# A change to a kernel

A Trainium2 kernel in raw Bass. Each change is traced through the code before it is run; then its result is given, and at the end why.

## The inputs

From the reference program:

~~~python
kernel_name = 'mk_sandwich_d1_jaxref_r8_631e5f'
~~~

The reference program's inputs, by name, type and shape:

~~~text
L0_attn_x: float32 [4, 512, 256]
L0_attn_Wq1: float32 [256, 128]
L0_attn_Wq2: float32 [128, 512]
L0_attn_Wk1: float32 [256, 128]
L0_attn_Wk2: float32 [128, 512]
L0_attn_Wv: float32 [256, 512]
L0_attn_Wo: float32 [512, 256]
L0_attn_norm_w: float32 [512]
L0_ffn_W1: float32 [6, 1024, 256]
L0_ffn_B1: float32 [6, 1024]
L0_ffn_W2: float32 [6, 256, 1024]
L0_ffn_B2: float32 [6, 256]
L0_ffn_LN_G: float32 [5, 256]
L0_ffn_LN_B: float32 [5, 256]
~~~

## The kernel

This version passes the check below. Parts that the changes do not touch are left out, as marked.

~~~python
import numpy as np
import concourse.bass as bass
from concourse import mybir
from contextlib import ExitStack
NT = 4
NB = 6
SPIN = 15
TAIL = 2
TOK = 512
TAIL = 2
LAG = 3
RING = 4
EARLY = 2
XR = 4
HR = 4
SR = 2
EPS_LN = 1e-5
EPS_RMS = 1e-6
A_AT = [0.0, 20.4, 55.5, 91.9]
A_LONG = [22.0, 31.5, 43.7, 43.1]
F_AT = 50.01
W_AT = 10.46
F_MIX = 5.97
F_STEP = 2.62
LASTS = {"sync": 0.45, "scalar": 0.62, "vector": 0.68, "gpsimd": 1.3, "tensor": 1.52,
         "_st": 0.41, "_mv": 0.16, "_nm": 0.6, "_rs": 1.05, "_ve": 0.22, "_ng": 0.22, "_nb": 0.22, "ms": 0.16,
         "turn": 0.6, "turned": 0.6, "zk": 0.84, "zq": 0.84, "rms": 0.6, "proj": 1.6, "ua": 1.07, "u": 0.62,
         "t1": 0.6, "t2": 0.72, "a": 0.73, "scan": 1.28, "olo": 0.8, "o": 0.68, "ssum": 1.36,
         "f_rs": 0.75, "f_nm": 0.41, "x1": 0.8, "ghi": 0.7, "gf": 0.66,
         "wp_hi": 1.06, "wv_hi": 1.06, "wo_hi": 1.06, "wq1_hi": 0.42, "wk1_hi": 0.42,
         "wp_lo": 1.45, "wq2_lo": 1.45, "wk2_lo": 1.45, "wv_lo": 2.4, "wo_lo": 2.4, "wq1_lo": 0.42, "wk1_lo": 0.8,
         "wo_scaled": 1.9, "wo_sum": 1.15, "wo_mean": 0.16, "bias": 0.23, "nw": 0.22,
         "sum1": 1.45, "sum2": 1.45, "mu": 0.27, "va": 0.27, "vae": 0.16, "rsd": 2.92, "nn": 0.74, "y": 0.74,
         "ft": 0.38, "inj": 1.9, "end": 1.6, "fin0": 0.41, "fin1": 0.75,
         "mhalf": 0.1, "quarter": 0.1, "half": 0.1, "one": 0.06, "warm": 2.9, "idle_in": 0.53, "spin": 5.7}
FREE = {"sync": 0.0, "scalar": 0.11, "vector": 0.09, "gpsimd": 0.05, "tensor": 0.16}
HOP = 0.07
LAND = 2.1
RATE = 2.4e5
def arrange(queues, ring_free, slot_free, moved):
    todo = {e: sorted(q, key=lambda o: (o[0], o[1])) for e, q in queues.items()}
    order = {e: [] for e in queues}
    clock = {e: 0.0 for e in queues}
    ends, issued = {}, set()
    banks, bank_of, prior = [None] * (RING + EARLY), {}, {}
    shut = set()
    slots, slot_of = [None] * XR, {}
    wire = 0.0
    def kept(who):
        if who[0] != "mm1":
            return shut
        last = who[1] == 4 * NB - 1
        return shut | set(range(RING - 2 if last else RING, RING + EARLY))
    def lasts(e, done):
        if done is None:
            return LASTS[e] if e != "gpsimd" else 0.69
        return LASTS.get(done[0], LASTS.get(done[0][-3:], LASTS[e]))
    def free(places, freed_by, but=()):
        found = None
        for i, who in enumerate(places):
            if i in but:
                continue
            if who is None:
                at = 0.0
            elif freed_by[who] in ends:
                at = ends[freed_by[who]] + HOP
            else:
                continue
# ... lines 69 to 71 left out
    def start(e, o):
        t = clock[e]
        for w in o[2]:
            if w[0] == "after":
                if w[1] not in issued:
                    return None
            elif w[0] == "ring":
                f = free(banks, ring_free, kept(w[1]))
                if f is None:
                    return None
                t = max(t, f[0])
                if w[1][0] == "turn" and w[1][1:3] not in slot_of:
                    f = free(slots, slot_free)
                    if f is None:
                        return None
# ... lines 87 to 89 left out
            elif w[0] == "give":
                f = free(slots, slot_free)
                if f is None:
                    return None
                t = max(t, f[0])
            elif w[0] == "claim":
                f = free(banks[w[1]:w[1] + 1], ring_free)
                if f is None:
                    return None
                t = max(t, f[0])
            elif w in ends:
                t = max(t, ends[w] + HOP)
# ... lines 102 to 104 left out
    while any(todo.values()):
# ... lines 106 to 141 left out
        if done:
            issued.add(done)
            ends[done] = t + spent
            if done in moved:
                wire = max(wire, t + spent) + moved[done] / RATE
                ends[done] = wire + LAND
        todo[e].remove(o)
        order[e].append(o)
    return order, bank_of, slot_of, prior
def f_key(g):
    return F_AT + F_MIX * min(g, 16) + F_STEP * max(g - 16, 0)
def sandwich(nc, x, wq1, wk1, wq2, wk2, wv, wo, nw, w1, b1, w2, b2, lng, lnb, ident_in, out):
    f32 = mybir.dt.float32
    f32r = mybir.dt.float32r
    ALU = mybir.AluOpType
    ACT = mybir.ActivationFunctionType
    ctx = ExitStack()
    with ctx:
        def sb(name, shape, dt=f32):
            return ctx.enter_context(nc.sbuf_tensor(name, shape, dt))
        X = sb("X", [128, NT, 4, 256])
        R = sb("R", [128, NT, 4, 256])
        XH = sb("XH", [128, XR, 2, TOK], f32r)
        XL = sb("XL", [128, XR, 2, TOK], f32r)
        WH = sb("WH", [128, 2, 4096], f32r)
        WL = sb("WL", [128, 2, 4096], f32r)
        STG = sb("STG", [128, SR, 1024])
        HH = sb("HH", [128, HR, TOK], f32r)
        HL = sb("HL", [128, HR, TOK], f32r)
        BS = sb("BS", [128, NB * 2])
        LG = sb("LG", [128, NB * 2 - 2])
        LB = sb("LB", [128, NB * 2 - 2])
        SA = sb("SA", [128, TOK])
        TB = sb("TB", [128, TOK])
        MB = sb("MB", [128, 2, TOK])
# ... lines 177 to 180 left out
        MU = sb("MU", [128, 16])
        VS = sb("VS", [128, 16])
        VN = sb("VN", [128, 16])
        RN = sb("RN", [128, 16])
        FB = sb("FB", [128, TOK])
        AB = sb("AB", [128, 2, TOK])
        KB = sb("KB", [128, 2, TOK])
        QB = sb("QB", [128, 4, TOK])
        SB = sb("SB", [128, 4, TOK])
        UH = sb("UH", [128, 2, TOK], f32r)
        UL = sb("UL", [128, 2, TOK], f32r)
        OH = sb("OH", [128, 2, TOK], f32r)
        OL = sb("OL", [128, 2, TOK], f32r)
        B1 = sb("B1", [128, NB * 8])
        NW = sb("NW", [128, 4])
        ID = sb("ID", [128, 128])
        ONE = sb("ONE", [128, 1])
        WARM = sb("WARM", [128, 1])
        QU = sb("QU", [128, 1])
        MH = sb("MH", [128, 16])
        ST = sb("ST", [128, NT, 4, 6])
        MV = sb("MV", [128, NT, 4, 2])
        VE = sb("VE", [128, NT, 4])
        RS = sb("RS", [128, NT, 4])
        MS = sb("MS", [128, NT, 4])
        NM = sb("NM", [128, NT, 4])
        NBS = sb("NBS", [128, NT, 4])
        HALF = sb("HALF", [128, 1])
        BK = [ctx.enter_context(nc.psum_tensor(f"BK{i}", [128, TOK], f32)) for i in range(8)]
        PA = [BK[6], BK[7]]
        ACC = [[BK[4], BK[5]], [BK[6], BK[7]]]
        SUMS = nc.dram_tensor("sums", (4 * NB, 2, 128, 16), f32, kind="Internal").ap()
        queues = {e: [] for e in ("sync", "scalar", "vector", "gpsimd", "tensor")}
        sems, place = {}, {}
        ring_free, slot_free = {}, {}
        bank_of, slot_of, moved = {}, {}, {}
        def op(engine, key, waits, emit, done=None, step=1):
            queues[engine].append((key, len(queues[engine]), waits, emit, done, step))
        def product(key, waits, emit, done, freed):
            ring_free[done] = freed
            op("tensor", key, [*waits, ("ring", done)], lambda e: emit(e, bank_of[done]), done)
        def load(key, dst, src, name, waits=(), engine="sync"):
            moved[name] = 4 * int(np.prod(dst.shape))
            op(engine, key, waits, lambda e: e.dma_start(dst, src), name, 16)
        AW = {"q1": 0, "k1": 256, "q2": 512, "k2": 1024, "v": 1536, "o": 2560}
        raw = {"q1": R[:, 3, 0, :], "k1": R[:, 3, 1, :],
# ... lines 227 to 232 left out
        for c in range(4):
            load(-100 + c, X[:, 0, c, :], x[0][:, c, :], (f"ldx0{c}",),
                 engine="sync" if c % 2 == 0 else "scalar")
        for w, key in (("q1", -97), ("k1", -96), ("q2", -93), ("k2", -92), ("v", -91)):
            load(key, raw[w], srcs[w], ("ldw_" + w,))
        load(-95, ID[:, :], ident_in, ("ldid",))
        for t in range(1, NT):
            load(-80 + t, X[:, t, :, :], x[t], (f"ldx{t}",))
        load(-85, NW[:, :], nw, ("ldnw",))
        load(-84, raw["o"], srcs["o"], ("ldw_o",))
        load(-70, B1[:, :], b1, ("ldb1",))
        load(-69, BS[:, :], b2, ("ldb2",))
        load(-68, LG[:, :], lng, ("ldlg",))
        load(-67, LB[:, :], lnb, ("ldlb",))
        op("vector", -100, [], lambda e: e.memset(ONE[:, :], 1.0), ("one",))
        op("gpsimd", -100, [], lambda e: e.memset(MH[:, :], -0.5), ("mhalf",))
# ... lines 249 to 252 left out
        def spin(e):
            for i in range(SPIN):
                r = e.matmul(PA[1][:, :], OH[:, 0, 0:128], OH[:, 0, :], start=True, stop=True)
            return r
        op("tensor", -100, [("idle_in",)], spin, ("spin",))
        op("scalar", -96.5, [("one",)], lambda e: e.activation(WARM[:, :], ONE[:, :], ACT.Gelu), ("warm",))
        def split(key, src, hi, lo, name, ready, hi_waits=(), lo_waits=(), lo_engine="gpsimd"):
            op("scalar", key, [*ready, *hi_waits],
               lambda e: e.activation(hi, src, ACT.Copy), (name + "_hi",))
            op(lo_engine, key + 0.5, [(name + "_hi",), *ready, *lo_waits],
               lambda e: e.tensor_tensor(lo, src, hi.bitcast(f32), ALU.subtract), (name + "_lo",))
        for w, key in (("q1", -60), ("k1", -59), ("q2", -12.6), ("k2", -12.4), ("v", -12.2)):
            a, early = AW[w], w in ("q1", "k1")
            split(key, raw[w], WH[:, 1, a:a + size[w]], WL[:, 1, a:a + size[w]], "w" + w, [("ldw_" + w,)],
                  hi_waits=[("after", ("xhi", "l1", 0, 1))] if w == "v" else [],
                  lo_waits=[("f_nm", c) for c in range(4)], lo_engine="vector" if early else "gpsimd")
        op("gpsimd", -2, [("ldw_o",), ("nw",)],
# ... lines 270 to 274 left out
        def piece(p):
            b, i = (p - 1) // 4, (p - 1) % 4
            src = (w1 if i < 2 else w2)[b][:, (i % 2) * 1024:(i % 2) * 1024 + 1024]
            return b, i, src, 1024 * i
        for p in range(1, 1 + 4 * NB):
# ... lines 280 to 307 left out
        op("gpsimd", 5.0, [("ldb2",), ("ldlb",)],
           lambda e: e.tensor_tensor(BS[:, 2:], BS[:, 2:], LB[:, :], ALU.add), ("bias",))
        def feat(t, k):
            return R[:, t, :, k * 128:(k + 1) * 128]
        def by_chunk(ap):
            return ap.rearrange("p (c m) -> p c m", c=4)
        def stats(key, name, t, src, ready, gap=0.0):
            for c in range(4):
                op("vector", key + gap * c, [w for w in ready(c)],
# ... lines 317 to 333 left out
            op("gpsimd", key + gap * 4 + 0.7, [(name + "_rs", t), (name + "_ng", t)],
               lambda e: e.tensor_tensor(NBS[:, t, :], NM[:, t, :], RS[:, t, :], ALU.mult), (name + "_nb", t))
        def norm(key, name, t, dst, src, gap=0.0, extra=()):
            for c in range(4):
                op("scalar", key + gap * c, [(name + "_nb", t), (name + "_rs", t), *extra],
                   lambda e, c=c: e.activation(dst[:, c, :], src(c), ACT.Identity, bias=NBS[:, t, c:c + 1],
                                               scale=RS[:, t, c:c + 1]),
                   (name + "_nm", t, c))
        def first_norm(K, src, ready):
            for c in range(4):
                op("vector", K + 0.4 * c, ready(c), lambda e, c=c: e.bn_stats(ST[:, 0, c, :], src(c)), ("f_st", c))
# ... lines 345 to 358 left out
            for k in range(2):
                def tr(e, bank, cs, k=k):
                    for c in cs:
                        m = e.transpose(bank[:, c * 128:(c + 1) * 128], R[:, 0, c, k * 128:(k + 1) * 128], ID[:, :])
                    return m
# ... lines 364 to 371 left out
                op("vector", K + 7 + 0.1 * k, [("xhi", "l1", 0, k), ("slot", "l1", 0)],
                   lambda e, k=k, ev=ev: e.tensor_tensor(XL[:, slot_of["l1", 0], k, :], bank_of[ev][:, :],
                                                         XH[:, slot_of["l1", 0], k, :].bitcast(f32), ALU.subtract),
                   ("xlo", "l1", 0, k))
        def turn(key, name, t, ready, last_use, gap=1.2):
            slot_free[name, t] = last_use
            for k in range(2):
                def tr(e, bank, k=k):
                    for c in range(4):
                        m = e.transpose(bank[:, c * 128:(c + 1) * 128], R[:, t, c, k * 128:(k + 1) * 128], ID[:, :])
                    return m
                ev = ("turn", name, t, k)
                product(key + gap * k, [*ready, ("ldid",)], tr, ev, ("xlo", name, t, k))
                op("scalar", key + gap * k + 0.8, [ev, ("slot", name, t)],
                   lambda e, k=k, ev=ev: e.activation(XH[:, slot_of[name, t], k, :], bank_of[ev][:, :], ACT.Copy),
                   ("xhi", name, t, k))
                if name == "l3":
                    op("scalar", key + gap * k + 1.3, [ev, ("after", ("xhi", name, t, k))],
                       lambda e, k=k, ev=ev: e.activation(feat(t, k), by_chunk(bank_of[ev][:, :]), ACT.Copy),
                       ("xn", t, k))
                op("vector", key + gap * k + 1.5,
                   [("xhi", name, t, k), ("slot", name, t)] + ([("xn", t, k)] if name == "l3" else []),
                   lambda e, k=k, ev=ev: e.tensor_tensor(XL[:, slot_of[name, t], k, :], bank_of[ev][:, :],
                                                         XH[:, slot_of[name, t], k, :].bitcast(f32), ALU.subtract),
                   ("xlo", name, t, k))
        def xt(name, t, k):
            return XH[:, slot_of[name, t], k, :], XL[:, slot_of[name, t], k, :]
        def mm3(e, dst, pairs, first=True, last=True, fresh=None):
            todo = []
            for (sh, sl), (mh, ml) in pairs:
                todo += [(sl, mh), (sh, ml), (sh, mh)]
            for i, (s, m) in enumerate(todo):
                r = e.matmul(dst, s, m, start=first and i == 0, stop=last and i == len(todo) - 1)
            return r
        def w_att(name, a, n):
            a += AW[name]
            return WH[:, 1, a:a + n], WL[:, 1, a:a + n]
        for t in range(NT):
            A, LONG = A_AT[t], A_LONG[t]
            def x_of(c, t=t):
                return X[:, t, c, :]
            def p_of(c):
                return PA[c // 2][:, (c % 2) * 256:(c % 2) * 256 + 256]
# ... lines 415 to 426 left out
                def up_hi(e, bank, w=w, t=t):
                    for k in range(2):
                        (wh, wl), (xh, xl) = w_att(w, 128 * k, 128), xt("l1", t, k)
                        e.matmul(bank[:, :], wl, xh, start=(k == 0), stop=False)
                        r = e.matmul(bank[:, :], wh, xh, start=False, stop=False)
                    return r
                def up_lo(e, w=w, t=t, half=half):
                    for k in range(2):
                        (wh, wl), (xh, xl) = w_att(w, 128 * k, 128), xt("l1", t, k)
                        r = e.matmul(bank_of[half][:, :], wh, xl, start=False, stop=(k == 1))
                    return r
# ... lines 438 to 456 left out
            for m in range(4):
                M = A + 2.0 + (LONG - 2) / 4 * m
                i = 4 * t + m
                p = i % 2
                def before(name, d=2, i=i):
                    return [(name, (i - d) // 4, (i - d) % 4)] if i >= d else []
                zk, v = ("zk", t, m), ("v", t, m)
                product(M, [("ulo", t, 1), ("wk2_lo",)],
                        lambda e, bank, m=m: mm3(e, bank[:, :], [(w_att("k2", 128 * m, 128), (UH[:, 1, :], UL[:, 1, :]))]),
                        zk, ("t1", t, m))
                product(M + 1.0, [("xlo", "l1", t, 1), ("wv_lo",), ("after", zk)],
                        lambda e, bank, m=m, t=t: mm3(e, bank[:, :], [(w_att("v", 512 * k + 128 * m, 128), xt("l1", t, k))
                                                                      for k in range(2)]),
                        v, ("o", t, m))
                ab, kb, qb, hb = AB[:, p, :], KB[:, p, :], QB[:, m, :], SB[:, m, :]
                op("scalar", M + 1.0, [zk, *before("t2", 1)],
                   lambda e, zk=zk: e.activation(FB[:, :], bank_of[zk][:, :], ACT.Tanh, scale=0.5), ("t1", t, m))
                op("scalar", M + 1.7, [("t1", t, m), ("quarter",), *before("kv"), *before("a")],
                   lambda e, kb=kb: e.activation(kb, FB[:, :], ACT.Tanh, scale=0.25, bias=QU[:, :]), ("t2", t, m))
                op("scalar", M + 2.4, [("t2", t, m), ("half",), *before("scan")],
                   lambda e, ab=ab, kb=kb: e.activation(ab, kb, ACT.Identity, scale=0.5, bias=HALF[:, :]), ("a", t, m))
                op("vector", M + 3.3, [v, ("t2", t, m)],
# ... lines 479 to 483 left out
                op("vector", M + 6.0, [("scan", t, m), ("q", t, m)],
                   lambda e, qb=qb, v=v: e.tensor_tensor(qb, qb, bank_of[v][:, :], ALU.mult), ("o", t, m))
                op("scalar", M + 7.4, [("o", t, m), *before("proj")],
                   lambda e, qb=qb, p=p: e.activation(OH[:, p, :], qb, ACT.Copy), ("ohi", t, m))
                op("scalar", M + 8.0, [("o", t, m)] + ([("rms", t - 1)] if t else []),
                   lambda e, qb=qb, hb=hb: e.activation(hb, qb, ACT.Square), ("osq", t, m))
                op("vector", M + 8.1, [("o", t, m), ("ohi", t, m), *before("proj")],
                   lambda e, qb=qb, p=p: e.tensor_tensor(OL[:, p, :], qb, OH[:, p, :].bitcast(f32), ALU.subtract),
                   ("olo", t, m))
                def proj(e, p=p, m=m):
                    wh, wl = w_att("o", 256 * m, 256)
                    for c in range(4):
                        oh, ol = (h[:, p, c * 128:(c + 1) * 128] for h in (OH, OL))
                        dst = PA[c // 2][:, (c % 2) * 256:(c % 2) * 256 + 256]
                        for i, (s, w) in enumerate(((ol, wh), (oh, wl), (oh, wh))):
                            r = e.matmul(dst, s, w, start=(m == 0 and c % 2 == 0 and i == 0),
                                         stop=(m == 3 and i == 2), skip_group_check=True)
                    return r
                op("tensor", M + 8.8, [("olo", t, m), ("ohi", t, m), ("wo_lo",)]
                   + ([("after", ("proj", t, m - 1))] if m else [("l2_nm", t - 1, c) for c in range(4)] if t else []), proj, ("proj", t, m))
            for m in range(1, 4):
                op("gpsimd", A + 2.0 + (LONG - 2) / 4 * m + 8.6,
                   [("osq", t, m), ("osq", t, 0) if m == 1 else ("ssum", t, m - 1)],
                   lambda e, m=m: e.tensor_tensor(SB[:, 0, :], SB[:, 0, :], SB[:, m, :], ALU.add), ("ssum", t, m))
            def rms(e, bank):
                for c in range(4):
                    r = e.matmul(bank[:, c:c + 1], SB[:, 0, c * 128:(c + 1) * 128], ONE[:, :],
                                 start=(c == 0), stop=True, skip_group_check=True)
                return r
            Z = M + 9.5
# ... lines 514 to 518 left out
            norm(Z + 4.5, "l2", t, R[:, t], p_of, 0.3, [("turned", k) if t == 0 else ("turn", "l1", t, k) for k in range(2)])
            for c in range(4):
                op("gpsimd", Z + 5.5 + 0.6 * c, [("l2_nm", t, c)],
                   lambda e, t=t, c=c: e.tensor_tensor(X[:, t, c, :], X[:, t, c, :], R[:, t, c, :], ALU.add),
                   ("x1", t, c))
            stats(Z + 7, "l3", t, x_of, lambda c, t=t: [("x1", t, c)], 0.4)
            norm(Z + 11.5, "l3", t, R[:, t], x_of, 0.3, [("x1", t, c) for c in range(4)])
            turn(Z + 13, "l3", t, [("l3_nm", t, c) for c in range(4)], ("mm1", t, 7))
        def gather(key, n, s, part, whole, ready, free):
            put, got = (f"put{s + 1}", n), (f"got{s + 1}", n)
            load(key, SUMS[n, s], part, put, [ready])
            src = SUMS[n, s].rearrange("(g q) b -> q g b", g=4)
            for h in range(4):
                load(key + 2.5 + 0.1 * h, whole[32 * h:32 * h + 32], src, got if h == 3 else (f"{got[0]}{'abc'[h]}", n),
                     [put, *free])
        def layer_norm(E, n, b, t):
            p, name = n % 2, f"f{b}"
            def before(*names):
                return [(x[:-1], n - 1, 1) if x in ("nn1", "ctr1") else (x, n - 1) for x in names if n]
            op("gpsimd", E + 1.5, [("y", n, 0), ("y", n, 1), *before("tr2")],
               lambda e: e.tensor_tensor(by_chunk(SA[:, :]), feat(t, 0), feat(t, 1), ALU.add), ("sum1", n))
            op("vector", E + 3.2, [("sum1", n), *before("red2")], lambda e: e.transpose(TB[:, :], SA[:, :]), ("tr1", n))
            op("vector", E + 3.9, [("tr1", n)],
               lambda e: e.tensor_reduce(P1[:, p, :], TB[:, :].rearrange("p (b f) -> p b f", f=32),
                                         mybir.AxisListType.X, ALU.add), ("red1", n))
            gather(E + 4.8, n, 0, P1[:, p, :], G1[:, p], ("red1", n), before("tot1"))
            op("vector", E + 9.8, [("got1", n), *before("mub")],
               lambda e: e.tensor_reduce(MU[:, :], G1[:, p].rearrange("p g b -> p b g"), mybir.AxisListType.X, ALU.add),
               ("tot1", n))
            op("vector", E + 10.2, [("tot1", n), *before("ctr1")],
               lambda e: e.transpose(MB[:, 0, :].rearrange("p (b f) -> p b f", f=32),
                                     MU[:, :].unsqueeze(2).to_broadcast([128, 16, 32])), ("mub", n))
            for k in range(2):
                op("vector", E + 11 + 0.7 * k, [("mub", n)],
                   lambda e, k=k: e.scalar_tensor_tensor(feat(t, k), by_chunk(MB[:, 0, :]), -1.0 / 256, feat(t, k),
                                                         ALU.mult, ALU.add), ("ctr", n, k))
                op("scalar", E + 12 + 0.7 * k, [("ctr", n, k), ("red1", n) if k else ("tr1", n)],
                   lambda e, k=k: e.activation(by_chunk((SA, TB)[k][:, :]), feat(t, k), ACT.Square), ("sqr", n, k))
            op("gpsimd", E + 13.5, [("sqr", n, 0), ("sqr", n, 1)],
               lambda e: e.tensor_tensor(SA[:, :], SA[:, :], TB[:, :], ALU.add), ("sum2", n))
            op("vector", E + 15.2, [("sum2", n)], lambda e: e.transpose(TB[:, :], SA[:, :]), ("tr2", n))
            op("vector", E + 15.9, [("tr2", n)],
               lambda e: e.tensor_reduce(P2[:, p, :], TB[:, :].rearrange("p (b f) -> p b f", f=32),
                                         mybir.AxisListType.X, ALU.add), ("red2", n))
            gather(E + 16.8, n, 1, P2[:, p, :], G2[:, p], ("red2", n), before("tot2"))
            op("vector", E + 21.8, [("got2", n), *before("vae")],
               lambda e: e.tensor_reduce(VS[:, :], G2[:, p].rearrange("p g b -> p b g"), mybir.AxisListType.X, ALU.add),
               ("tot2", n))
            op("vector", E + 22.1, [("tot2", n)] + before("rsd"),
               lambda e: e.tensor_scalar(VN[:, :], VS[:, :], 1.0 / 256, EPS_LN, ALU.mult, ALU.add), ("vae", n))
            op("gpsimd", E + 22.5, [("vae", n), ("mhalf",)] + before("rsb"),
               lambda e: e.tensor_tensor(RN[:, :], VN[:, :], MH[:, :], ALU.pow), ("rsd", n))
            op("vector", E + 25.5, [("rsd", n), *before("nn1")],
               lambda e: e.transpose(MB[:, 1, :].rearrange("p (b f) -> p b f", f=32),
                                     RN[:, :].unsqueeze(2).to_broadcast([128, 16, 32])), ("rsb", n))
            slot_free[name, t] = ("mm1", n + 4, 7)
            for k in range(2):
                g, s = LG[:, 2 * b + k:2 * b + k + 1], LB[:, 2 * b + k:2 * b + k + 1]
                op("vector", E + 26.2 + 0.7 * k, [("rsb", n), ("ldlg",), ("sqr", n, k)],
                   lambda e, k=k, g=g: e.scalar_tensor_tensor(feat(t, k), feat(t, k), g, by_chunk(MB[:, 1, :]),
                                                              ALU.mult, ALU.mult), ("nn", n, k))
                op("scalar", E + 27 + 0.7 * k, [("nn", n, k), ("ldlb",), ("slot" if k else "give", name, t)],
                   lambda e, k=k, s=s: e.activation(by_chunk(XH[:, slot_of[name, t], k, :]), feat(t, k),
                                                    ACT.Identity, bias=s), ("xhi", name, t, k))
                op("vector", E + 27.8 + 0.7 * k, [("xhi", name, t, k)],
                   lambda e, k=k, s=s: e.scalar_tensor_tensor(
                       by_chunk(XL[:, slot_of[name, t], k, :]), feat(t, k), s,
                       by_chunk(XH[:, slot_of[name, t], k, :].bitcast(f32)), ALU.add, ALU.subtract),
                   ("xlo", name, t, k))
        END = [ACC[0][0], ACC[0][1], BK[RING - 2], BK[RING - 1]]
        ends = []
        def inject(K, n, t, b):
            for k in range(2):
                op("scalar", K - 12 + 0.7 * k, [("xlo", f"f{b - 1}", t, k), ("bias",), ("ldb2",)],
                   lambda e, k=k: e.activation(feat(t, k), feat(t, k), ACT.Identity,
                                               bias=BS[:, 2 * b + k:2 * b + k + 1]), ("res", k))
            def put(e):
                for c in range(4):
                    for k in range(2):
                        r = e.matmul(END[c][:, 128 * k:128 * k + 128], feat(t, k)[:, c, :], ID[:, :],
                                     start=(k == 0), stop=False, skip_group_check=True)
                return r
            op("tensor", K, [("res", 0), ("res", 1), *(("z_nm", n - 2, c) for c in range(4)),
                             ("claim", RING - 2), ("claim", RING - 1)], put, ("inj", n))
        def last_tile(E, n, t, b):
            done = [(x, n, j) for j in range(8 - TAIL, 8) for x in ("hlo", "ghi")]
            done += [("wp_lo", 3 + 4 * b + i, h) for i in range(2) for h in range(2)]
            for c in range(4):
                def both(e, c=c):
                    for f in ends[8 - TAIL:]:
                        r = f(e, chunks=(c,))
                    return r
                K = E + 1.4 * c
                op("tensor", E - 2 + 0.5 * c, [*done, ("after", ("mm2", n, 7 - TAIL) if c == 0 else ("end", c - 1))],
                   both, ("end", c))
                half = AB[:, c // 2, 256 * (c % 2):256 * (c % 2) + 256]
                op("vector", K + 0.4, [("end", c)], lambda e, c=c: e.bn_stats(ST[:, t, c, :], END[c][:, 0:256]), ("z_st", n, c))
                op("vector", K + 0.5, [("z_st", n, c)], lambda e, c=c: e.bn_aggr(MV[:, t, c, :], ST[:, t, c, :]), ("z_mv", n, c))
                op("gpsimd", K + 0.8, [("z_mv", n, c)],
                   lambda e, c=c: e.tensor_scalar(VE[:, t, c:c + 1], MV[:, t, c, 1:2], EPS_LN, 1.0, ALU.add, ALU.mult),
                   ("z_ve", n, c))
                op("gpsimd", K + 0.9, [("z_ve", n, c), ("mhalf",)],
                   lambda e, c=c: e.tensor_tensor(RS[:, t, c:c + 1], VE[:, t, c:c + 1], MH[:, 0:1], ALU.pow),
                   ("z_rs", n, c))
                op("scalar", K + 0.8, [("z_mv", n, c)],
                   lambda e, c=c: e.activation(MS[:, t, c:c + 1], MV[:, t, c, 0:1], ACT.Copy, scale=-1.0), ("z_ng", c))
                op("scalar", K + 0.9, [("z_ng", c), ("end", c)],
                   lambda e, c=c, half=half: e.activation(half, END[c][:, 0:256], ACT.Identity, bias=MS[:, t, c:c + 1]),
                   ("z_ct", c))
                op("vector", K + 2.0, [("z_ct", c), ("z_rs", n, c), ("inj", n)],
                   lambda e, c=c, half=half: e.scalar_tensor_tensor(R[:, t, c, :], half, RS[:, t, c:c + 1], X[:, t, c, :],
                                                                    ALU.mult, ALU.add), ("fin0", t, c))
                load(K + 3, out[t][:, c, :], R[:, t, c, :], ("stored", t, c), [("fin0", t, c)])
        for n in range(4 * NB):
            b, t = n // 4, n % 4
            src = "l3" if b == 0 else f"f{b - 1}"
            acc = 0 if n < 2 else (n + 1) % 2
            for j in range(8):
                g = 8 * n + j
                K = f_key(g)
                def at(name, d, g=g):
                    return [(name, (g - d) // 8, (g - d) % 8)] if g >= d else []
                ev = ("mm1", n, j)
                if j == 0:
                    steps2 = []
                def mm1(e, bank, b=b, t=t, j=j, src=src):
                    return mm3(e, bank[:, :], [((WH[:, b % 2, 1024 * k + 128 * j:1024 * k + 128 * j + 128],
                                                 WL[:, b % 2, 1024 * k + 128 * j:1024 * k + 128 * j + 128]),
                                                xt(src, t, k)) for k in range(2)])
                product(K, [("xlo", src, t, 1), *(("wp_lo", 1 + 4 * b + i, h) for i in range(2) for h in range(2))], mm1, ev, ("hlo", n, j))
                hs = g % HR
                bias = B1[:, 8 * b + j:8 * b + j + 1]
                op("scalar", K + 1.5, [("mm1", n, j), *at("mm2", HR), ("ldb1",)],
                   lambda e, ev=ev, hs=hs, bias=bias: e.activation(HH[:, hs, :], bank_of[ev][:, :], ACT.Gelu, bias=bias),
                   ("ghi", n, j))
                op("scalar", K + 2.2, [("mm1", n, j), ("after", ("ghi", n, j))],
                   lambda e, ev=ev, bias=bias: e.activation(bank_of[ev][:, :], bank_of[ev][:, :], ACT.Gelu, bias=bias),
                   ("gf", n, j))
# ... lines 657 to 659 left out
                def mm2(e, b=b, j=j, hs=hs, acc=acc):
                    for k in range(2):
                        a = 2048 + 256 * j + 128 * k
                        wh, wl = WH[:, b % 2, a:a + 128], WL[:, b % 2, a:a + 128]
                        for i, (w, h) in enumerate(((wl, HH), (wh, HH), (wh, HL))):
                            r = e.matmul(ACC[acc][k][:, :], w, h[:, hs, :], start=(j == 0 and i == 0),
                                         stop=(j == 7 and i == 2))
                    return r
                def by_token(e, chunks=range(4), b=b, j=j, hs=hs):
                    a = 2048 + 256 * j
                    wh, wl = WH[:, b % 2, a:a + 256], WL[:, b % 2, a:a + 256]
                    for c in chunks:
                        hh, hl = (h[:, hs, c * 128:(c + 1) * 128] for h in (HH, HL))
                        for i, (h, w) in enumerate(((hh, wl), (hh, wh), (hl, wh))):
                            r = e.matmul(END[c][:, 0:256], h, w, start=False, stop=(j == 7 and i == 2),
                                         skip_group_check=True)
                    return r
                free = [("after", ("mm2", n, j - 1))]
                if j == 0:
                    free = ([("claim", RING + i) for i in range(EARLY)] if n == 0 else
                            [("l2_nm", NT - 1, c) for c in range(4)] if n == 2 else
                            [("y", max(n - 2, n // 2), k) for k in range(2)] if n < 4 * NB - 2 else
                            [("z_nm", n - 2, c) for c in range(4)])
                if n == 4 * NB - 1:
                    ends.append(by_token)
                    if j == 0:
                        inject(f_key(g + LAG) + 1.2, n, t, b)
                        free = [("after", ("inj", n))]
                    if j >= 8 - TAIL:
                        continue
                    mm2 = by_token
                op("tensor", f_key(g + LAG) + 1.3, [("hlo", n, j), ("ghi", n, j), *(("wp_lo", 3 + 4 * b + i, h) for i in range(2) for h in range(2)), *free],
                   mm2, ("mm2", n, j))
            E = f_key(8 * n + 7 + LAG) + 3.0
            if n == 4 * NB - 1:
                last_tile(E, n, t, b)
                continue
            for k in range(2):
                op("vector", E + 0.7 * k, [("mm2", n, 7), ("ldb2",), ("bias",)],
                   lambda e, t=t, k=k, acc=acc, b=b: e.scalar_tensor_tensor(
                       feat(t, k), by_chunk(ACC[acc][k][:, :]), BS[:, 2 * b + k:2 * b + k + 1], feat(t, k),
                       ALU.add, ALU.add), ("y", n, k))
            if b < NB - 1:
                layer_norm(E, n, b, t)
                continue
            def token(c, acc=acc):
                return ACC[acc][c // 2][:, (c % 2) * 256:(c % 2) * 256 + 256]
            for c in range(4):
                def tr(e, t=t, c=c, token=token):
                    for k in range(2):
                        m = e.transpose(token(c)[:, 128 * k:128 * k + 128], feat(t, k)[:, c, :], ID[:, :])
                    return m
                K = E + 2 + 1.3 * c
                op("tensor", K, [("y", n, k) for k in range(2)], tr, ("ft", n, c))
                seen = ("ft", n, c | 1)
                op("vector", K + 0.5, [seen], lambda e, t=t, c=c, token=token: e.bn_stats(ST[:, t, c, :], token(c)),
                   ("z_st", n, c))
                op("vector", K + 0.9, [("z_st", n, c)],
                   lambda e, t=t, c=c: e.bn_aggr(MV[:, t, c, :], ST[:, t, c, :]), ("z_mv", n, c))
                op("gpsimd", K + 1.2, [("z_mv", n, c)],
                   lambda e, t=t, c=c: e.tensor_scalar(VE[:, t, c:c + 1], MV[:, t, c, 1:2], EPS_LN, 1.0, ALU.add, ALU.mult),
                   ("z_ve", n, c))
                op("gpsimd", K + 1.3, [("z_ve", n, c), ("mhalf",)],
                   lambda e, t=t, c=c: e.tensor_tensor(RS[:, t, c:c + 1], VE[:, t, c:c + 1], MH[:, 0:1], ALU.pow),
                   ("z_rs", n, c))
                op("vector", K + 2.0, [("z_rs", n, c), *(("ft", n, d) for d in range(4))],
                   lambda e, t=t, c=c, token=token: e.tensor_scalar(R[:, t, c, :], token(c), MV[:, t, c, 0:1],
                                                                    RS[:, t, c:c + 1], ALU.subtract, ALU.mult),
                   ("z_nm", n, c))
                eng = "gpsimd" if c % 2 else "vector"
                op(eng, K + 2.5, [("z_nm", n, c)],
                   lambda e, t=t, c=c: e.tensor_tensor(R[:, t, c, :], R[:, t, c, :], X[:, t, c, :], ALU.add),
                   (f"fin{c % 2}", t, c))
                load(K + 3, out[t][:, c, :], R[:, t, c, :], ("stored", t, c), [(f"fin{c % 2}", t, c)])
        op("sync", 1e9, [("stored", NT - 1, 3)], lambda e: None)
        order, banks, slots, prior = arrange(queues, ring_free, slot_free, moved)
        bank_of.update((d, BK[i]) for d, i in banks.items())
        slot_of.update(slots)
        owner = {}
        for e, q in order.items():
            for key, _, waits, emit, done, step in q:
# ... lines 741 to 743 left out
                if s not in sems:
                    sems[s] = [ctx.enter_context(nc.semaphore("s_" + s)), 0]
                    owner[s] = e
                assert owner[s] == e, s
                sems[s][1] += step
                place[done] = sems[s][1]
        def resolve(w):
            return prior[w] if w[0] in ("ring", "slot", "claim", "give") else None if w[0] == "after" else w
        def issue(eng, name):
            seen = {}
            for key, _, waits, emit, done, step in order[name]:
                for w in waits:
                    w = resolve(w)
                    if w is None:
                        continue
                    s, v = w[0], place[w]
                    if seen.get(s, 0) < v:
                        seen[s] = v
                        eng.wait_ge(sems[s][0], v)
                last = emit(eng)
                if done is not None:
                    last.then_inc(sems[done[0]][0], step)
        block = ctx.enter_context(nc.Block())
        @block.sync
        def _(eng):
            issue(eng, "sync")
        @block.scalar
        def _(eng):
            issue(eng, "scalar")
        @block.vector
        def _(eng):
            issue(eng, "vector")
        @block.gpsimd
        def _(eng):
            issue(eng, "gpsimd")
        @block.tensor
        def _(eng):
            issue(eng, "tensor")
def kernel(**inputs):
    import concourse.bacc as bacc
    from concourse.bass_utils import run_bass_kernel_spmd
    a = {k[3:]: np.asarray(v) for k, v in inputs.items()}
    feat = {
        "x": a["attn_x"].reshape(4, 4, 128, 256).transpose(0, 2, 1, 3),
        "wq1": a["attn_Wq1"].reshape(2, 128, 128).transpose(1, 0, 2).reshape(128, 256),
# ... lines 789 to 804 left out
    for name, v in feat.items():
        v = np.ascontiguousarray(v)
        arrays[f"in_{name}"] = v
        args.append(nc.dram_tensor(f"in_{name}", v.shape, mybir.dt.from_np(v.dtype), kind="ExternalInput").ap())
    out = nc.dram_tensor("out_0", (4, 128, 4, 256), mybir.dt.float32, kind="ExternalOutput").ap()
    sandwich(nc, *args, out)
    r = run_bass_kernel_spmd(nc, [arrays], core_ids=[0])
    got = np.asarray(r.results[0]["out_0"])
    return got.transpose(0, 2, 1, 3).reshape(4, 512, 256)
~~~

## The check

Each version is built for the chip and then run in the instruction-level simulator with its race detector on. The run must end, and the outputs must be finite and agree with the reference within bounds. A version can fail by a data race, a semaphore race, a deadlock, NaN or inf, wrong values, a read of memory that it has not written, or a refusal by the build. The simulator fills memory that was never written with NaN and refuses most reads of bytes that still belong to an earlier tile.

## Change 1, to the kernel above

~~~diff
--- before.py
+++ after.py
@@ -31,7 +31,7 @@
          "wp_lo": 1.45, "wq2_lo": 1.45, "wk2_lo": 1.45, "wv_lo": 2.4, "wo_lo": 2.4, "wq1_lo": 0.42, "wk1_lo": 0.8,
          "wo_scaled": 1.9, "wo_sum": 1.15, "wo_mean": 0.16, "bias": 0.23, "nw": 0.22,
          "sum1": 1.45, "sum2": 1.45, "mu": 0.27, "va": 0.27, "vae": 0.16, "rsd": 2.92, "nn": 0.74, "y": 0.74,
-         "ft": 0.38, "inj": 1.9, "end": 1.6, "fin0": 0.41, "fin1": 0.75,
+         "ft": 0.38, "pre": 0.4, "end": 1.6, "fin0": 0.41, "fin1": 0.75,
          "mhalf": 0.1, "quarter": 0.1, "half": 0.1, "one": 0.06, "warm": 2.9, "idle_in": 0.53, "spin": 5.7}
 FREE = {"sync": 0.0, "scalar": 0.11, "vector": 0.09, "gpsimd": 0.05, "tensor": 0.16}
 HOP = 0.07
@@ -209,6 +209,7 @@
         BK = [ctx.enter_context(nc.psum_tensor(f"BK{i}", [128, TOK], f32)) for i in range(8)]
         PA = [BK[6], BK[7]]
         ACC = [[BK[4], BK[5]], [BK[6], BK[7]]]
+        TURNS = nc.dram_tensor("turns", (3, TOK, 256), f32, kind="Internal").ap()
         SUMS = nc.dram_tensor("sums", (4 * NB, 2, 128, 16), f32, kind="Internal").ap()
         queues = {e: [] for e in ("sync", "scalar", "vector", "gpsimd", "tensor")}
         sems, place = {}, {}
@@ -525,12 +526,11 @@
             norm(Z + 11.5, "l3", t, R[:, t], x_of, 0.3, [("x1", t, c) for c in range(4)])
             turn(Z + 13, "l3", t, [("l3_nm", t, c) for c in range(4)], ("mm1", t, 7))
         def gather(key, n, s, part, whole, ready, free):
-            put, got = (f"put{s + 1}", n), (f"got{s + 1}", n)
+            put = (f"put{s + 1}", n)
             load(key, SUMS[n, s], part, put, [ready])
             src = SUMS[n, s].rearrange("(g q) b -> q g b", g=4)
             for h in range(4):
-                load(key + 2.5 + 0.1 * h, whole[32 * h:32 * h + 32], src, got if h == 3 else (f"{got[0]}{'abc'[h]}", n),
-                     [put, *free])
+                load(key + 2.5 + 0.1 * h, whole[32 * h:32 * h + 32], src, (f"got{s + 1}", n, h), [put, *free])
         def layer_norm(E, n, b, t):
             p, name = n % 2, f"f{b}"
             def before(*names):
@@ -542,7 +542,7 @@
                lambda e: e.tensor_reduce(P1[:, p, :], TB[:, :].rearrange("p (b f) -> p b f", f=32),
                                          mybir.AxisListType.X, ALU.add), ("red1", n))
             gather(E + 4.8, n, 0, P1[:, p, :], G1[:, p], ("red1", n), before("tot1"))
-            op("vector", E + 9.8, [("got1", n), *before("mub")],
+            op("vector", E + 9.8, [*(("got1", n, h) for h in range(4)), *before("mub")],
                lambda e: e.tensor_reduce(MU[:, :], G1[:, p].rearrange("p g b -> p b g"), mybir.AxisListType.X, ALU.add),
                ("tot1", n))
             op("vector", E + 10.2, [("tot1", n), *before("ctr1")],
@@ -561,7 +561,7 @@
                lambda e: e.tensor_reduce(P2[:, p, :], TB[:, :].rearrange("p (b f) -> p b f", f=32),
                                          mybir.AxisListType.X, ALU.add), ("red2", n))
             gather(E + 16.8, n, 1, P2[:, p, :], G2[:, p], ("red2", n), before("tot2"))
-            op("vector", E + 21.8, [("got2", n), *before("vae")],
+            op("vector", E + 21.8, [*(("got2", n, h) for h in range(4)), *before("vae")],
                lambda e: e.tensor_reduce(VS[:, :], G2[:, p].rearrange("p g b -> p b g"), mybir.AxisListType.X, ALU.add),
                ("tot2", n))
             op("vector", E + 22.1, [("tot2", n)] + before("rsd"),
@@ -587,19 +587,27 @@
                    ("xlo", name, t, k))
         END = [ACC[0][0], ACC[0][1], BK[RING - 2], BK[RING - 1]]
         ends = []
+        def to_tokens(key, who, place, t, tmp, ready):
+            rows = TURNS[place].rearrange("(b j) f -> j b f", j=32)
+            for k in range(2):
+                op("vector", key + 0.7 * k, ready(k), lambda e, k=k: e.transpose(by_chunk(tmp[k]), feat(t, k)), ("swap", *who, k))
+                for g in range(4):
+                    a = 128 * k + 32 * g
+                    load(key + 1 + 0.7 * k + 0.1 * g, rows[:, :, a:a + 32],
+                         tmp[k][32 * g:32 * g + 32].rearrange("j (b i) -> j b i", i=32), ("away", *who, k, g), [("swap", *who, k)])
+            load(key + 6, R[:, t, :, :], TURNS[place].rearrange("(c p) f -> p c f", c=4), ("tokens", *who),
+                 [("away", *who, k, g) for k in range(2) for g in range(4)])
         def inject(K, n, t, b):
             for k in range(2):
                 op("scalar", K - 12 + 0.7 * k, [("xlo", f"f{b - 1}", t, k), ("bias",), ("ldb2",)],
                    lambda e, k=k: e.activation(feat(t, k), feat(t, k), ACT.Identity,
                                                bias=BS[:, 2 * b + k:2 * b + k + 1]), ("res", k))
-            def put(e):
-                for c in range(4):
-                    for k in range(2):
-                        r = e.matmul(END[c][:, 128 * k:128 * k + 128], feat(t, k)[:, c, :], ID[:, :],
-                                     start=(k == 0), stop=False, skip_group_check=True)
-                return r
-            op("tensor", K, [("res", 0), ("res", 1), *(("z_nm", n - 2, c) for c in range(4)),
-                             ("claim", RING - 2), ("claim", RING - 1)], put, ("inj", n))
+            to_tokens(K - 10, ("last",), 2, t, [QB[:, k, :] for k in range(2)],
+                      lambda k: [("res", k), *((x, NT - 1, k) for x in ("ohi", "osq", "olo"))])
+            for c in range(4):
+                op("scalar", K - 1 + 0.2 * c, [("tokens", "last"), *(("y", n - 2, k) for k in range(2)),
+                                               *([("claim", RING - 4 + c)] if c >= 2 else [])],
+                   lambda e, c=c: e.activation(END[c][:, 0:256], R[:, t, c, :], ACT.Copy), ("pre", c))
         def last_tile(E, n, t, b):
             done = [(x, n, j) for j in range(8 - TAIL, 8) for x in ("hlo", "ghi")]
             done += [("wp_lo", 3 + 4 * b + i, h) for i in range(2) for h in range(2)]
@@ -625,7 +633,7 @@
                 op("scalar", K + 0.9, [("z_ng", c), ("end", c)],
                    lambda e, c=c, half=half: e.activation(half, END[c][:, 0:256], ACT.Identity, bias=MS[:, t, c:c + 1]),
                    ("z_ct", c))
-                op("vector", K + 2.0, [("z_ct", c), ("z_rs", n, c), ("inj", n)],
+                op("vector", K + 2.0, [("z_ct", c), ("z_rs", n, c), ("pre", c)],
                    lambda e, c=c, half=half: e.scalar_tensor_tensor(R[:, t, c, :], half, RS[:, t, c:c + 1], X[:, t, c, :],
                                                                     ALU.mult, ALU.add), ("fin0", t, c))
                 load(K + 3, out[t][:, c, :], R[:, t, c, :], ("stored", t, c), [("fin0", t, c)])
@@ -678,13 +686,12 @@
                 if j == 0:
                     free = ([("claim", RING + i) for i in range(EARLY)] if n == 0 else
                             [("l2_nm", NT - 1, c) for c in range(4)] if n == 2 else
-                            [("y", max(n - 2, n // 2), k) for k in range(2)] if n < 4 * NB - 2 else
-                            [("z_nm", n - 2, c) for c in range(4)])
+                            [("y", max(n - 2, n // 2), k) for k in range(2)])
                 if n == 4 * NB - 1:
                     ends.append(by_token)
                     if j == 0:
                         inject(f_key(g + LAG) + 1.2, n, t, b)
-                        free = [("after", ("inj", n))]
+                        free = [("pre", c) for c in range(4)]
                     if j >= 8 - TAIL:
                         continue
                     mm2 = by_token
@@ -704,15 +711,24 @@
                 continue
             def token(c, acc=acc):
                 return ACC[acc][c // 2][:, (c % 2) * 256:(c % 2) * 256 + 256]
+            if t < 2:
+                to_tokens(E + 1.5, ("tile", t), t, t, [SA[:, :], TB[:, :]],
+                          lambda k, n=n, t=t: [("y", n, k), ("red2", 4 * NB - 5)] + ([("away", "tile", t - 1, k, g) for g in range(4)] if t else []))
+                def token(c, t=t):
+                    return R[:, t, c, :]
             for c in range(4):
                 def tr(e, t=t, c=c, token=token):
                     for k in range(2):
                         m = e.transpose(token(c)[:, 128 * k:128 * k + 128], feat(t, k)[:, c, :], ID[:, :])
                     return m
                 K = E + 2 + 1.3 * c
-                op("tensor", K, [("y", n, k) for k in range(2)], tr, ("ft", n, c))
-                seen = ("ft", n, c | 1)
-                op("vector", K + 0.5, [seen], lambda e, t=t, c=c, token=token: e.bn_stats(ST[:, t, c, :], token(c)),
+                if t < 2:
+                    seen = all_in = [("tokens", "tile", t)]
+                    K += 12
+                else:
+                    op("tensor", K, [("y", n, k) for k in range(2)], tr, ("ft", n, c))
+                    seen, all_in = [("ft", n, c | 1)], [("ft", n, d) for d in range(4)]
+                op("vector", K + 0.5, seen, lambda e, t=t, c=c, token=token: e.bn_stats(ST[:, t, c, :], token(c)),
                    ("z_st", n, c))
                 op("vector", K + 0.9, [("z_st", n, c)],
                    lambda e, t=t, c=c: e.bn_aggr(MV[:, t, c, :], ST[:, t, c, :]), ("z_mv", n, c))
@@ -722,7 +738,7 @@
                 op("gpsimd", K + 1.3, [("z_ve", n, c), ("mhalf",)],
                    lambda e, t=t, c=c: e.tensor_tensor(RS[:, t, c:c + 1], VE[:, t, c:c + 1], MH[:, 0:1], ALU.pow),
                    ("z_rs", n, c))
-                op("vector", K + 2.0, [("z_rs", n, c), *(("ft", n, d) for d in range(4))],
+                op("vector", K + 2.0, [("z_rs", n, c), *all_in],
                    lambda e, t=t, c=c, token=token: e.tensor_scalar(R[:, t, c, :], token(c), MV[:, t, c, 0:1],
                                                                     RS[:, t, c:c + 1], ALU.subtract, ALU.mult),
                    ("z_nm", n, c))
~~~

### Trace

1. The hunks in diff order.
   - `LASTS`: `"inj"` becomes `"pre"`. This only changes a duration estimate.
   - `TURNS`: a new DRAM tensor (3, 512, 256) fp32.
   - `gather`: the four reads share semaphore `got1` or `got2`, as `(name, n, h)`.
   - `tot1` and `tot2` wait for all four h.
   - `to_tokens`: a vector transpose into tmp, eight DMAs to `TURNS`, and one DMA back into `R[:, t]`.
   - `inject`: the identity matmuls are replaced by `to_tokens` on QB and scalar copies `pre` into `END[c]`.
   - `fin0` waits for `pre`.
   - The first mm2 of n = 22 waits for `y`, and that of n = 23 waits for `pre`.
   - Tiles n = 20 and 21 go through SA, TB and `TURNS` instead of `ft`. `token` then reads R, and `seen`/`all_in` follow.

2. `gather` counts. Per n, four DMAs add 16 each, so `got1` stands at 64n before tile n, and its places are 64n+16, +32, +48 and +64. `tot1` emits waits up to 64(n+1). Could tile n+1 fill the count? Its reads carry `before("tot1")`, so they are issued only after tot1 of tile n. For n = 0 the last wait is 64, for n = 10 it is 704, and for n = 19 it is 1280. Each needs every increment issued so far, so nothing else can meet the final one. The lower three waits may be met by any of the four transfers, but no access lies between them and the full one. The data access is therefore safe.

3. Layout of `to_tokens`. `feat(t, k)` is `[128, 4, 128]` with feature 128k+32g+i on partition 32g+i, and token 32b+j at flat column 32b+j (b 0..15). The 32x32 block transpose puts token 32b+j, feature 128k+32g+i at tmp partition 32g+j, column 32b+i. The DMA sends `tmp[k][32g:32g+32]`, viewed as (j, b, i), to `rows[j, b, a+i]` with `a = 128k+32g`, which is row 32b+j and column 128k+32g+i.
   - First trip k=0, g=0: columns 0..31. Middle k=0, g=3: 96..127. Last k=1, g=3: 224..255.
   - All 256 columns and all 512 rows are written before the read.
   - The read `"(c p) f -> p c f"` gives token 128c+p at `R[p, t, c, :]`, the layout of `X[:, t, c, :]`. Source and destination shapes are both [32, 16, 32], then [128, 4, 256].
   - The partition step stays in dim 0, and the DMAs come from sync between SBUF and DRAM, with no cast.
   - The transpose is fp32 on vector, SBUF to SBUF, from one input. Blocks of 32 never cross a chunk edge, since 128 = 4·32.

4. Who orders the bytes of R? Each `away` waits for its `swap`, and `tokens` waits for all eight `away`, so both reads of `feat(t, 0)` and `feat(t, 1)` end before `R[:, t]` is overwritten. For n = 20 and 21 the swap waits for `("y", n, k)`. For the last tile it waits for `("res", k)`, and `res` follows `xlo` f4, the last reader of the old value. The `TURNS` places 0, 1 and 2 are distinct.

5. tmp buffers. SA and TB were last used by tile 19: `tr2` reads SA and `red2` reads TB, and the swap waits for `("red2", 19)`. Here 4·6−5 = 19, and this tile still runs `layer_norm` because b = 4. Tile 21 additionally waits for `away` of tile 20 with the same k. QB slices 0 and 1 were last read by `ohi`, `osq` and `olo` of tile 3 with m = k. All three are waited for, so those reads are covered.

6. The `away` semaphore. If tile 20 is issued in key order, k = 0 ends at 64 and k = 1 at 128. Can swap 0 of tile 21 pass `wait_ge(away, 64)` on k = 1 increments while a k = 0 transfer still reads SA? The Trainium skill's DMA page warns that two DMAs in flight on one semaphore can fill each other's count. The keys put `z_st` of tile 20 at no more than E+18.4 and swap 0 of tile 21 at E+20.96+1.5 = E+22.5. `z_st` waits for `tokens`, which waits for all eight `away`. With that vector order, 128 has been reached before the wait at 64 is looked at. `arrange` is partly left out, so the order rests on the keys.
   - The last tile's swap has key f_key(187)+1.2−10, about f_key(178)+14.8. Tile 21's `tokens` is at f_key(178)+10.5.
   - In key order, sync therefore waits for tile 21's full count before issuing the last group.
   - Should the left-out scheduler interleave the groups, a partial count would be ambiguous. This is the residual doubt.

7. The seed in `END`. The banks are BK4, BK5, BK2 and BK3. by_token uses `start=False` throughout, with no clear. What are the bits over columns 0:256? Tile 21 has acc = (21+1)%2 = 0, and its mm2 at j = 0 starts with `start=True` over all 512 columns of BK4 and BK5, which clears the bits and then sets each written column. Nothing clears them afterwards, because tile 21 no longer has `ft`. The tensor engine last wrote BK2 and BK3 in an mm1 whose `mm3` begins with start over 512 columns. The skill's PSUM page says scalar writes leave the bits alone and a later matmul without `first_mm` adds onto engine data where the bit is set. All bits are set on all four partition quadrants, so the non-zero seed is added to rather than overwritten. The activation writes fp32 from SBUF, which is legal. Columns 256:512 are never read.

8. Bank ordering. `pre` waits for `("y", 21, k)` for both k, the final readers of BK4 and BK5. For c = 2, 3 the claims are RING−4+c = 2 and 3, and `prior` resolves them to the freeing `hlo`, which follows mm1, ghi and gf of that bank. Could mm1 of tile 23 take these banks? `kept` bars range(2, 6) for it. The line that records a claim is left out, so keeping tile 22 out after the claim is not printed. The mm2 of tile 23 at j = 0 waits for all four `pre`, and later matmuls and `end` follow on the same tensor queue.

9. Removed waits. Tile 22 (acc 1) now waits for y of tile 20. Tile 20 no longer transposes into BK6 and BK7, so y is their last reader. Tile 22's own `ft` writes BK6 and BK7, while tile 23 uses BK4, BK5, BK2 and BK3. `fin0` overwrites `R[:, 3, c]` and waits for `("pre", c)`, the reader of that slice.

10. Tiles 20 and 21 downstream. `z_st` reads `R[:, t, c, :]` after `tokens`, at width 256. `z_nm` works in place with identical input and output addresses, after `z_rs`, hence after the stats. The default arguments bind the new `token`, and the unused `tr` does nothing.

11. A cycle? `pre` at scalar key up to f_key(187)+0.8 precedes ghi (23, 4) at f_key(188)+1.5, whose wait on mm2 (23, 0) would need `pre`. The printed `start` admits an operation only once its waits are in `ends`, so the streams come out in dependency order. Names agree: `("away", "tile", t-1, k, g)` matches `("away", *who, k, g)`. The owners of `away`, `tokens`, `swap` and `pre` are one engine each.

12. Weighing. No certain fault appeared. The riskiest new access is the scalar seed in PSUM, closed by mm2's `start=(j == 0 and i == 0)` of tile 21 and mm3's start in the ring banks. The next is the partial count on `away`, a possible semaphore race, closed in key order by `tokens` waiting for all eight. The forecast is that this version passes.

Verdict before the run: it passes the check (chance of passing: 73 in 100).

### Result

The version failed with a semaphore race.

~~~text
SemaphoreRace: DVE (I-2550) waits for semaphore $120 s_got1 >= 16, which can be met by SP (I-81) (incremented it to 16) and also by SP (I-84) (incremented it to 64): on hardware the wait may pass after either.
~~~

## Trying a fix

The message says that the vector wait `s_got1 >= 16` can be met by I-81, which brings the count to 16, or I-84, which brings it to 64. `gather` now puts its four reads on one semaphore without waits between them, and `issue` emits every rising value: 16, 32, 48, 64. The fourth read is ordered neither after the wait at 16 nor after the first read's increment. A repair must emit only the highest value per semaphore and operation, here 64; `issue` cures both `tot` operations at once. The same slip stands in `away`: `tokens` climbs through eight counts. Separate groups need their own `away` and `tokens` semaphores, since the last swap's key precedes tile 21's `z_st`.

~~~diff
--- before.py
+++ after.py
@@ -595,7 +595,7 @@
                     a = 128 * k + 32 * g
                     load(key + 1 + 0.7 * k + 0.1 * g, rows[:, :, a:a + 32],
-                         tmp[k][32 * g:32 * g + 32].rearrange("j (b i) -> j b i", i=32), ("away", *who, k, g), [("swap", *who, k)])
-            load(key + 6, R[:, t, :, :], TURNS[place].rearrange("(c p) f -> p c f", c=4), ("tokens", *who),
-                 [("away", *who, k, g) for k in range(2) for g in range(4)])
+                         tmp[k][32 * g:32 * g + 32].rearrange("j (b i) -> j b i", i=32), (f"away{place}", k, g), [("swap", *who, k)])
+            load(key + 6, R[:, t, :, :], TURNS[place].rearrange("(c p) f -> p c f", c=4), (f"tokens{place}",),
+                 [(f"away{place}", k, g) for k in range(2) for g in range(4)])
         def inject(K, n, t, b):
             for k in range(2):
@@ -606,5 +606,5 @@
                       lambda k: [("res", k), *((x, NT - 1, k) for x in ("ohi", "osq", "olo"))])
             for c in range(4):
-                op("scalar", K - 1 + 0.2 * c, [("tokens", "last"), *(("y", n - 2, k) for k in range(2)),
+                op("scalar", K - 1 + 0.2 * c, [("tokens2",), *(("y", n - 2, k) for k in range(2)),
                                                *([("claim", RING - 4 + c)] if c >= 2 else [])],
                    lambda e, c=c: e.activation(END[c][:, 0:256], R[:, t, c, :], ACT.Copy), ("pre", c))
@@ -714,5 +714,5 @@
             if t < 2:
                 to_tokens(E + 1.5, ("tile", t), t, t, [SA[:, :], TB[:, :]],
-                          lambda k, n=n, t=t: [("y", n, k), ("red2", 4 * NB - 5)] + ([("away", "tile", t - 1, k, g) for g in range(4)] if t else []))
+                          lambda k, n=n, t=t: [("y", n, k), ("red2", 4 * NB - 5)] + ([("away0", h, g) for h in range(2) for g in range(4)] if t else []))
                 def token(c, t=t):
                     return R[:, t, c, :]
@@ -724,5 +724,5 @@
                 K = E + 2 + 1.3 * c
                 if t < 2:
-                    seen = all_in = [("tokens", "tile", t)]
+                    seen = all_in = [(f"tokens{t}",)]
                     K += 12
                 else:
@@ -769,4 +769,5 @@
             seen = {}
             for key, _, waits, emit, done, step in order[name]:
+                need = {}
                 for w in waits:
                     w = resolve(w)
@@ -774,4 +775,6 @@
                         continue
                     s, v = w[0], place[w]
+                    need[s] = max(need.get(s, 0), v)
+                for s, v in need.items():
                     if seen.get(s, 0) < v:
                         seen[s] = v
~~~

`tot1` and `tot2` now wait once at 64(n+1), a count that needs all four reads; the next tile's reads follow that operation. Each `away` group is waited for at 128 on its own semaphore, and each `tokens` semaphore gets one increment. Tile 21's first swap waits for four more transfers, with no cycle back. Four more semaphores are used than in the failing version. Doubt remains over bank claims in left-out lines and the scalar seed in PSUM. Chance of passing: 77 in 100.

The patched version passed the check.

The run confirms that one wait per semaphore and operation satisfies the check; the patched version was not run on a chip. For `tot1` and `tot2` it only quiets the check, since the wait at 64(n+1) already stood before each read. In key order, swap 0 of tile 21 gains no order either. The cause's "Separate groups need their own" is not proven: no run tested the new `issue` without the split, and in key order sync separates the groups. Its "A repair must emit only the highest value" is too strict: a semaphore for each read, as before the change, with a wait on each, would leave no shared count within a tile either.

## Why change 1 failed

To DMAs in flight on one semaphore the check applies this rule at each emitted wait for at least a count: an increment that the wait does not count must be ordered after the wait or after the increments that it counts. Before the change each of the four reads had its own semaphore, so no count was shared within a tile.

Only the checker objects to the reported wait: the Trainium skill's page on DMA says that the full count means landed.

The trace in hindsight. Step 2 went wrong. It stated the fault, "The lower three waits may be met by any of the four transfers", then closed it with "no access lies between them and the full one". That answers a data race, and the check lists a semaphore race separately. Its arithmetic (64n+16 to 64n+64, 704, 1280) holds.

Step 6 repeats the error. It made ambiguity depend on the left-out scheduler interleaving groups, but seven of the eight waits of `tokens` are ambiguous inside one group in any order: for tile 20, 16 to 112 can each be met by different transfers. Its key sums are right. In key order they protect the bytes that swap 0 of tile 21 overwrites, but they do not order the `k = 1` increments after the `k = 0` ones. In the patched version that swap lists all eight transfers of `away0` and waits once, at 128.

Step 12 then rated only `away` a possible semaphore race and dropped `got1`. In the earlier passing kernel `tot1` waited for only one of the four, `("got1", n)`, that of the last read.

To carry over. When a change makes several in-flight DMAs share one semaphore, list every `wait_ge` value the consumer emits. Under this check a value is a semaphore race when some in-flight DMA's increment that it does not count is ordered neither after the wait nor after the increments that it counts, even if the full wait follows before any access.
